# A change to a kernel

A Trainium2 kernel in raw Bass. Each change is traced through the code before it is run; then its result is given, and at the end why.

## The inputs

From the reference program:

~~~python
kernel_name = 'mk_adj_ffn_d2_adj_r2_2003b8'
~~~

The reference program's inputs, by name, type and shape:

~~~text
x: float32 [4096, 128]
adj: float32 [4096, 4096]
L0_gnn_gat_W: float32 [3, 128, 128]
L0_gnn_gat_a: float32 [3, 256, 1]
L0_gnn_edge_Wih: float32 [384, 128]
L0_gnn_edge_Whh: float32 [384, 128]
L0_gnn_edge_bih: float32 [384]
L0_gnn_edge_bhh: float32 [384]
L0_gnn_node_Wih: float32 [384, 128]
L0_gnn_node_Whh: float32 [384, 128]
L0_gnn_node_bih: float32 [384]
L0_gnn_node_bhh: float32 [384]
L0_ffn_Wr: float32 [128, 8]
L0_ffn_W1s: float32 [128, 512]
L0_ffn_b1s: float32 [512]
L0_ffn_W2s: float32 [512, 128]
L0_ffn_b2s: float32 [128]
L0_ffn_W1p: float32 [8, 128, 512]
L0_ffn_b1p: float32 [8, 512]
L0_ffn_W2p: float32 [8, 512, 128]
L0_ffn_b2p: float32 [8, 128]
L1_gnn_W1: float32 [128, 16]
L1_gnn_W2: float32 [16, 128, 128]
L1_gnn_b: float32 [16, 128]
L1_ffn_Wg: float32 [128, 8]
L1_ffn_bg: float32 [8]
L1_ffn_bias: float32 [8]
L1_ffn_W1: float32 [8, 128, 256]
L1_ffn_b1: float32 [8, 256]
L1_ffn_W2: float32 [8, 256, 128]
L1_ffn_b2: float32 [8, 128]
~~~

## The kernel

This version passes the check below. Parts that the changes do not touch are left out, as marked.

~~~python
import math
from contextlib import ExitStack
import concourse.bass as bass
from concourse import mybir
F32, BF16, FP16 = mybir.dt.float32, mybir.dt.bfloat16, mybir.dt.float16
I32, I16, F8 = mybir.dt.int32, mybir.dt.int16, mybir.dt.float8e4
BYTES = {F32: 4, BF16: 2, FP16: 2, I32: 4, I16: 2, F8: 1}
ALU = mybir.AluOpType
ACT = mybir.ActivationFunctionType
AX = mybir.AxisListType.X
ROP = bass.bass_isa.ReduceOp
ds = bass.ds
P = 128
N = 4096
NT = N // P
CH = 512
NC = N // CH
HEADS = 3
RB = 1024
NRB = N // RB
HB = 4
CW = 1024
NW = N // CW
TS = 4
AS = 4
# ... lines 26 to 31 stand in the diff
SHIFT = 713.0 / 64.0
PART = KL * HEADS
POISON = float(2.0 ** 60)
CLEAN = float(2.0 ** 40)
LN2 = math.log(2.0)
LN2_HI = 355.0 / 512.0
LN2_LO = LN2 - LN2_HI
ROUND = float(1.5 * 2 ** 23)
# ... lines 40 to 46 left out
C_ID, C_OFF, C_ONE, C_SD, C_SC, C_KK, C_PR, C_SG, C_AV, C_ST, C_END = (
# ... lines 48 to 50 left out
def build(nc, a, out):
    with ExitStack() as ctx:
# ... lines 53 to 56 left out
        def sb(name, shape, dt, kb=None):
            size = BYTES[dt] * math.prod(shape[1:])
            if kb is None:
                off = small[0]
                small[0] = (off + size + 63) // 64 * 64
                assert small[0] <= R
            else:
                off = R + int(kb * KB)
            return nc.alloc_sbuf_tensor_at(name, shape, dt, offset=off)
# ... lines 66 to 69 left out
        class Chain:
            def __init__(self, eng, s, start=0):
                self.eng, self.s, self.start, self.n = eng, s, start, 0
            def link(self, ins):
                ins.then_inc(self.s, 1)
                self.n += 1
                self.eng.wait_ge(self.s, self.start + self.n)
# ... lines 77 to 79 left out
        selD, selCf = cst[:, C_SD:C_SD + 6], cst[:, C_SC:C_SC + 6]
# ... lines 81 to 84 left out
        selC = sb("selC", [P, 6], BF16)
        dpt = sb("dpt", [P, 2 * NT * HEADS], F32)
        wm = sb("wm", [P, 2 * NT * HEADS], F32)
        lev = sb("lev", [P, KL], F32)
# ... lines 89 to 91 left out
        zero = sb("zero", [P, CH], BF16)
        xT = sb("xT", [P, N], F32, 0)
        hT = sb("hT", [P, N], F32, 16)
# ... lines 95 to 97 left out
        sqT = [sb(f"sqT{i}", [P, CH], F32, kb) for i, kb in enumerate((48, 50, 120, 122))]
# ... lines 99 to 105 left out
        uvx = sb("uvx", [P, NT, 3, 6], BF16, 193.25)
        negs = sb("negs", [P, NT], F32, 194.5)
        Pb = sb("Pb", [P, N], BF16, 144)
        zs = sb("zs", [P, NT, 18], F32, 144)
        z6 = sb("z6", [P, NT, 6], F32, 147)
# ... lines 111 to 135 stand in the diff
        Tt = [sb(f"Tt{i}", [P, HEADS + 1, 2, P], BF16, 48 + 2 * i) for i in range(AS)]
        ss = [sb(f"ss{i}", [P, HEADS, RB], BF16, 64 + 6 * i) for i in range(2)]
        ph = [sb(f"ph{i}", [P, HEADS, RB], BF16, 76 + 6 * i) for i in range(2)]
        pl = [sb(f"pl{i}", [P, HEADS, RB], BF16, 88 + 6 * i) for i in range(2)]
        KR = sb("KR", [P, HEADS, N], I16, 100)
# ... lines 141 to 148 left out
        gR = [sb(f"gR{i}", [P, CH], F32, 40 + 2 * i) for i in range(2)]
        gZ = [sb(f"gZ{i}", [P, CH], F32, 44 + 2 * i) for i in range(2)]
        gM = [sb(f"gM{i}", [P, CH], F32, 48 + 2 * i) for i in range(2)]
        gU = [sb(f"gU{i}", [P, CH], F32, 52 + 2 * i) for i in range(2)]
# ... lines 153 to 186 left out
        psum = ctx.enter_context(nc.psum_tensor("psum", [P, NC, CH], F32))
        flat = psum[:, :, :].rearrange("p b c -> p (b c)")
        hT_d = dram("hT_d", [P, N], F32)
# ... lines 190 to 198 left out
        dve_steps, dve_lv, dve_ffn0, dve_gru, dve_ffn1 = S("dve_steps", "dve_lv", "dve_ffn0", "dve_gru", "dve_ffn1")
# ... lines 200 to 207 left out
        range_l, range_g, groups_ok, frac_ok, wm_ok = S(
            "range_l", "range_g", "groups_ok", "frac_ok", "wm_ok")
        lv_cap, lv_exp, lv_w, lv_sum, lv_copied, lv_ind, lv_sel = S(
            "lv_cap", "lv_exp", "lv_w", "lv_sum", "lv_copied", "lv_ind", "lv_sel")
        ly_in, ly_mask, ly_sum, ly_diag, ly_w, ly_cap, ly_exp, lv_all, dve_ly = S(
            "ly_in", "ly_mask", "ly_sum", "ly_diag", "ly_w", "ly_cap", "ly_exp", "lv_all", "dve_ly")
        kr_ok, kr_out, den_out, den_back, rden_ok, rden_out = S(
            "kr_ok", "kr_out", "den_out", "den_back", "rden_ok", "rden_out")
        th_in, th_hi, th_lo = S("th_in", "th_hi", "th_lo")
# ... lines 217 to 241 left out
        def wide(q):
            return ds(q * CW, CW)
        block = ctx.enter_context(nc.Block())
        @block.sync
        def _(sp):
# ... lines 247 to 252 left out
            for n in range(MS, NT):
                if n == NT // 2:
                    sp.wait_ge(ln_done, 2)
                    sp.dma_start(hT_d, hT[:, :]).then_inc(spilled, 16)
# ... lines 257 to 259 left out
                sp.dma_start(diag_d.rearrange("(a b) -> a b", a=16),
                             bass.AP(adj.tensor, 0, [[256 * (N + 1), 16], [N + 1, 256]])).then_inc(x_in, 16)
            sp.wait_ge(nsign_ok, 1)
            nsign = sp.value_load(nsg[0:1, 0:1], min_val=1, max_val=2)
            with sp.If(nsign == 2):
# ... lines 265 to 281 stand in the diff
            sp.wait_ge(den_out, 16)
            sp.dma_start(den96[:, :], den_d.rearrange("i (a b) -> (i a) b", b=P)).then_inc(den_back, 16)
            sp.wait_ge(kr_out, 16)
            sp.dma_start(KR[:, :, :].rearrange("p i n -> p (i n)"),
                         kr_d.rearrange("i n -> (i n)").partition_broadcast(P)).then_inc(kr_out, 16)
            with sp.Fori(0, nsign) as sg:
                with sp.Fori(0, NT // TS) as i:
                    for s in range(TS):
                        sp.wait_ge(t_lo, sg * NT + TS * i + s + TS + 1)
                        sp.dma_start(T_d[ds((sg * NT + TS * i + s) * P, P), :],
                                     tb[s][:, :, :, :].rearrange("p h l f -> p (h l f)")).then_inc(t_out[s], 16)
            for s in range(TS):
                sp.wait_ge(t_out[s], nsign * (16 * NT // TS) + 16)
# ... lines 295 to 300 left out
            with sp.Fori(0, NRB) as rb:
                with sp.Fori(0, nsign) as sg:
                    with sp.Fori(0, NT // AS) as i:
                        for s in range(AS):
                            n = (rb * nsign + sg) * NT + AS * i + s
# ... lines 306 to 309 left out
                            sp.dma_start(Tt[s][:, :, :, :].rearrange("p h l f -> p (h l f)"),
                                         T_d[ds((sg * NT + AS * i + s) * P, P), :]).then_inc(a_in[s], 16)
# ... lines 312 to 320 left out
            def ffn_loads(k, nE, nF):
# ... lines 322 to 334 left out
                def weights(q, e):
                    sp.dma_start(mB[e][:, :], mk_d[k][e, ds(q * CW, CW)].partition_broadcast(P)).then_inc(mB_in[e // 2], 16)
# ... lines 337 to 357 left out
            with sp.Fori(1, NT // 4) as i:
                for s in range(4):
                    sp.wait_ge(l_lo, 4 * i + s - 3)
                    sp.dma_start(A4[s][:, :], adj[ds((4 * i + s) * P, P), :]).then_inc(l_in[s], 16)
# ... lines 362 to 365 left out
            sp.wait_ge(spilled, 16)
        @block.gpsimd
        def _(pool):
            pool.wait_ge(range_l, 1)
# ... lines 370 to 379 stand in the diff
                pool.wait_ge(es_out, HEADS * rb + HEADS + 1)
                for q in range(rb * RB // CH, (rb + 1) * RB // CH):
                    c = slice(q * CH, (q + 1) * CH)
                    pool.tensor_tensor(esT[:, c], esT[:, c], esP[:, 1, c], ALU.add).then_inc(es_add, 1)
                    pool.wait_ge(es_add, q + 1)
                    pool.tensor_tensor(esT[:, c], esT[:, c], esP[:, 2, c], ALU.add).then_inc(es_ok, 1)
            for rb in range(NRB):
                with pool.Fori(0, nsign) as sg:
                    for lo, hi in ((0, rb * TPB), (rb * TPB, rb * TPB + TPB), (rb * TPB + TPB, NT)):
                        if lo == hi:
                            continue
                        with pool.Fori(lo // AS, hi // AS) as i:
                            for s in range(AS):
                                n = (rb * nsign + sg) * NT + AS * i + s
                                pool.wait_ge(a_in[s], ((rb * nsign + sg) * (NT // AS) + i) * 32 + 32)
                                if lo == rb * TPB:
                                    blk = Ab[s][:, ds((AS * i + s - rb * TPB) * P, P)]
# ... lines 397 to 415 left out
            def bilinear_weights():
                pool.wait_ge(b_hi, 1)
                pool.tensor_tensor(bw2[1][:, :], bw2f[:, :], bw2[0][:, :], ALU.subtract).then_inc(b_w_lo, 1)
                pool.wait_ge(b_hi, 2)
                pool.tensor_tensor(bw1b[1][:, :], bw1[:, :], bw1b[0][:, :], ALU.subtract).then_inc(b_w_lo, 1)
# ... lines 421 to 427 left out
            def split_x(n, s):
                hi = Xb[0][:, ds(n, 1), :].rearrange("p o f -> p (o f)")
                pool.wait_ge(b_x_hi, n + 1)
                pool.tensor_tensor(Xb[1][:, ds(n, 1), :].rearrange("p o f -> p (o f)"), xf[s][:, :], hi,
                                   ALU.subtract).then_inc(b_x, 1)
# ... lines 433 to 442 left out
        def ln_scalar(act):
# ... lines 444 to 456 left out
            def turned_back(hf):
                act.wait_ge(ln_back, hf + 1)
                nc.scalar.activation(hT[:, hf * N // 2:(hf + 1) * N // 2], flat[:, hf * N // 2:(hf + 1) * N // 2],
                                     ACT.Copy).then_inc(ln_done, 1)
# ... lines 461 to 473 left out
        def lt_scalar(act, k, between=lambda: None):
            for q in range(NC):
# ... lines 476 to 478 left out
                nc.scalar.activation(sqT[q % 4][:, :], hc[:, q * CH:(q + 1) * CH],
# ... lines 480 to 484 left out
        def _(act):
            ln_scalar(act)
            act.wait_ge(nsign_ok, 1)
            nsign = act.value_load(nsg[0:1, 0:1], min_val=1, max_val=2)
            signed = act.value_load(nsg[0:1, 2:3], min_val=0, max_val=1)
            act.wait_ge(frac_ok, 1)
            nc.scalar.activation(wm[:, :], f6[:, :, :].rearrange("p s t -> p (s t)"), ACT.Exp).then_inc(wm_ok, 1)
# ... lines 492 to 509 stand in the diff
                with act.Fori(0, NT // TS) as i:
                    for s in range(TS):
                        n = sg * NT + TS * i + s
                        act.wait_ge(t_mul, n + TS + 1)
                        act.wait_ge(t_out[s], (sg * (NT // TS) + i) * 16 + 16)
                        nc.scalar.activation(tb[s][:, :, 0, :], tf[s][:, :, :], ACT.Copy).then_inc(t_hi, 1)
            act.sem_inc(a_relu, 1)
            def weigh(rb, m, s):
                t = AU * m + s
                n = rb * nsign * NT + t
# ... lines 520 to 526 stand in the diff
                    nc.scalar.activation(Ab[s % AS][:, :], Ab[s % AS][:, :], ACT.Relu,
                                         scale=sgnT[:, ds(t, 1)]).then_inc(a_relu, 1)
                act.wait_ge(a_relu, signed * (n + 1) + 1)
                act.wait_ge(a_prep, n + 1)
                act.wait_ge(a_mm, n + 1)
                nc.scalar.activation(Ahi[s % AS][:, :], Ab[s % AS][:, :], ACT.Copy).then_inc(a_hi, 1)
            def evacuate(rb):
                act.wait_ge(a_mm, (rb + 1) * nsign * NT + AS)
                nc.scalar.activation(nsT[:, rb * RB:(rb + 1) * RB], flat[:, HEADS * RB:], ACT.Copy).then_inc(ns_out, 1)
                nc.scalar.activation(esP[:, 2, rb * RB:(rb + 1) * RB], flat[:, 2 * RB:HEADS * RB],
                                     ACT.Copy).then_inc(ns_out, 1)
# ... lines 538 to 547 left out
            def gates(n, s):
                act.wait_ge(g_ps, n + 1)
                act.wait_ge(g_new, n + 1)
                nc.scalar.activation(gR[s][:, :], psum[:, 4 * s, :], ACT.Sigmoid,
                                     bias=gbr[:, s, 0:1]).then_inc(g_gate, 1)
                nc.scalar.activation(gZ[s][:, :], psum[:, 4 * s + 1, :], ACT.Sigmoid,
                                     bias=gbr[:, s, 1:2]).then_inc(g_gate, 1)
            def candidate(n, s):
                act.wait_ge(g_nin, n + 3)
                nc.scalar.activation(gM[s][:, :], gM[s][:, :], ACT.Tanh, bias=gruB[:, 2 * s, 2:3]).then_inc(g_tanh, 1)
# ... lines 558 to 565 left out
            def ffn_weights(k, nE, nF):
                act.wait_ge(r_in, 96 * (k + 1))
                for i in range(2):
                    nc.scalar.activation(fW[i][0][:, 0:nE * nF * P], fWs[i][:, 0:nE * nF * P],
                                         ACT.Copy).then_inc(fw_hi, 1)
            def ffn_scalar(k, nE, nF, func):
                for q in range(NC):
                    act.wait_ge(ln_done, 3 + NC * 2 * k + q)
                    nc.scalar.activation(hTp[0][:, q * CH:(q + 1) * CH], hT[:, q * CH:(q + 1) * CH],
                                         ACT.Copy).then_inc(fh_hi, 1)
                act.sem_inc(act_done[k], 2)
                ring, hold = (9, 8)[k], (3, 4)[k]
                def high(q, j):
                    act.wait_ge(act_done[k], q * (nE * nF) + 2 + j + 1)
                    act.wait_ge(down_done[k], q * nE + (j - ring) // nF + hold + 1)
                    nc.scalar.activation(hidp[j % ring][:, 0, :], hid[j % HB][:, :],
                                         ACT.Copy).then_inc(hid_hi[k], 1)
                def hidden(q, j):
                    act.wait_ge(hid_lo[k], q * (nE * nF) + j + 1)
                    act.wait_ge(up_done[k], q * (nE * nF) + j + 1)
                    nc.scalar.activation(hid[j % HB][:, :], flat[:, j % 2 * CW:j % 2 * CW + CW], func,
                                         bias=fB1[:, j:j + 1]).then_inc(act_done[k], 1)
# ... lines 588 to 594 left out
                nc.scalar.activation(rs[:, 3, :], rs[:, 2, :], ACT.Exp).then_inc(r_exp, 1)
                for b in range(4):
                    act.wait_ge(r_tr, 4 * k + b + 1)
                    half = N // 2 + b % 2 * (N // 4)
                    nc.scalar.activation(mk8[:, b * N // 4:(b + 1) * N // 4], flat[0:NE, half:half + N // 4],
                                         ACT.Copy).then_inc(r_mk8, 1)
# ... lines 601 to 612 left out
            nc.scalar.activation(bw2[0][:, :], bw2f[:, :], ACT.Copy).then_inc(b_hi, 1)
            nc.scalar.activation(bw1b[0][:, :], bw1[:, :], ACT.Copy).then_inc(b_hi, 1)
            for q in range(NC):
                act.wait_ge(ln_done, 3 + NC + q)
                nc.scalar.activation(h3b[0][:, q * CH:(q + 1) * CH], hT[:, q * CH:(q + 1) * CH],
                                     ACT.Copy).then_inc(b_hi, 1)
            act.wait_ge(b_node_ok, 1)
            act.sem_inc(b_prod_a, 2)
            def scaled_products(n, s):
                act.wait_ge(b_ps, n + 1)
                act.wait_ge(b_half, n + 1)
                for k in range(K1 // 2):
                    last = nc.scalar.activation(
                        prod[s][:, :, k], psum[:, 4 * s + k // 4, k % 4 * P:k % 4 * P + P], ACT.Copy,
                        scale=nodek[:, ds(n, 1), k:k + 1].rearrange("p o k -> p (o k)"))
                last.then_inc(b_prod_a, 1)
            def high_x(n, s):
                act.wait_ge(b_sum, n + 3)
                nc.scalar.activation(Xb[0][:, ds(n, 1), :].rearrange("p o f -> p (o f)"), xf[s][:, :],
                                     ACT.Copy).then_inc(b_x_hi, 1)
# ... lines 633 to 641 left out
            with act.Fori(0, NT // 4) as i:
                for s in range(4):
                    act.wait_ge(l_in[s], i * 16 + 16)
                    act.wait_ge(l_mm, 4 * i + s + 1)
                    nc.scalar.activation(A4hi[s][:, :], A4[s][:, :], ACT.Copy).then_inc(l_hi, 1)
# ... lines 647 to 658 left out
        def lt_tensor(pe, k):
# ... lines 660 to 667 left out
            for q in range(NC):
                pe.wait_ge(lt_squared, NC * k + q + 1)
                for t in range(4):
                    last = nc.tensor.matmul(psum[:, 0, 4 * q + t:4 * q + t + 1], sqT[q % 4][:, t * P:(t + 1) * P],
                                            mean[:, 0:1], start=(q == 0 and t == 0), stop=True,
                                            skip_group_check=True)
# ... lines 674 to 681 left out
        def _(pe):
# ... lines 683 to 698 left out
            for b in range(2):
                nc.tensor.matmul(psum[:, b, 0:288], zero[:, 0:P], zero[:, 0:288], start=True, stop=False,
                                 skip_group_check=True)
            def sums(mask, uv, done):
                for t in range(NT):
                    last = nc.tensor.matmul(psum[:, t // 16, 18 * (t % 16):18 * (t % 16) + 18],
                                            mask(t * P, P), uv,
                                            start=False, stop=False, skip_group_check=True)
# ... lines 707 to 717 left out
            with pe.If(nsign == 2):
                with pe.Fori(0, NT) as t:
                    pe.wait_ge(x_mask, t + 2)
                    sums(lambda c, w: Pb[:, c:c + w], uvx[:, ds(t, 1), :, :].rearrange("p o a b -> p (o a b)"), x_sum)
            pe.wait_ge(groups_ok, 1)
            groups = pe.value_load(nsg[0:1, 1:2], min_val=1, max_val=1 << 20)
            def levels(mask, w, done):
                for q in range(NC):
                    last = nc.tensor.matmul(psum[:, q, :], w,
                                            mask(q * CH, CH), start=False, stop=False,
# ... lines 728 to 739 stand in the diff
                        pe.wait_ge(ly_mask, g * NT + t + 2)
# ... lines 741 to 756 stand in the diff
                    pe.wait_ge(t_lo, n + 1)
                    pe.wait_ge(t_mul, n + 1)
                    nc.tensor.transpose(psum[:, s, HEADS * P:], hT[:, t * P:(t + 1) * P], ident)
                    for w, (x, y) in enumerate(((0, 0), (0, 1), (1, 0))):
                        last = nc.tensor.matmul(psum[:, s, 0:HEADS * P], hTs[x][:, t * P:(t + 1) * P],
                                                gwb[y][:, :], start=(w == 0), stop=(w == 2))
                    last.then_inc(t_ps, 1)
            pe.sem_inc(a_mm, AS)
            pe.wait_ge(t_lo, nsign * NT + TS)
# ... lines 766 to 872 left out
            for t in range(NT):
# ... lines 874 to 876 left out
                for w, (x, y) in enumerate(((0, 0), (0, 1), (1, 0))):
                    last = nc.tensor.matmul(psum[:, 0, K1 * t:K1 * t + K1], h3b[x][:, t * P:(t + 1) * P],
                                            bw1b[y][:, :], start=(t == 0 and w == 0), stop=True,
                                            skip_group_check=True)
# ... lines 881 to 898 left out
            for q in range(NC):
                nc.tensor.matmul(psum[:, q, :], wb[:, :], hT[:, q * CH:(q + 1) * CH], start=True, stop=False,
                                 skip_group_check=True)
            pe.wait_ge(b_x, NT + 2)
            pe.sem_inc(l_mm, 4)
            with pe.Fori(0, NT // 4) as i:
                for s in range(4):
# ... lines 906 to 908 left out
                    for w, mv in ((0, A4hi), (0, A4lo), (1, A4hi)):
                        for q in range(NC):
                            last = nc.tensor.matmul(psum[:, q, :], Xb[w][:, ds(n, 1), :].rearrange("p o f -> p (o f)"),
                                                    mv[s][:, q * CH:(q + 1) * CH], start=False, stop=False,
                                                    skip_group_check=True)
# ... lines 914 to 917 left out
        def _(dve):
# ... lines 919 to 934 left out
            def ln_vector():
                def centred(hf):
# ... lines 937 to 941 left out
                    V.tensor_tensor(hn[:, t, :], ps, stat[:, 1, t].unsqueeze(2).to_broadcast([P, 16, P]),
                                    ALU.subtract).then_inc(ln_centred, 1)
# ... lines 944 to 967 left out
            def low_weights(k, nE, nF):
                for i in range(2):
                    dve.wait_ge(fw_hi, 2 * k + i + 1)
                    V.tensor_tensor(fW[i][1][:, 0:nE * nF * P], fWs[i][:, 0:nE * nF * P],
                                    fW[i][0][:, 0:nE * nF * P], ALU.subtract).then_inc(f_lo, 1)
            def lt_vector(k, between=lambda: None):
                for q in range(NC):
                    xq = slice(q * CH, (q + 1) * CH)
                    dve.wait_ge(lt_mean, NC * k + q + 1)
                    V.tensor_tensor(hc[:, xq], xT[:, xq], psum[:, q, :], ALU.subtract).then_inc(lt_centred, 1)
# ... lines 978 to 981 left out
                inverse_root(slice(0, NT)).then_inc(ln_normed, 1)
                for q in range(NC):
                    xq = slice(q * CH, (q + 1) * CH)
                    dve.wait_ge(ln_back, 3 + NC * k + q)
                    V.tensor_tensor(hT[:, xq], hc[:, xq], psum[:, q, :], ALU.mult).then_inc(ln_done, 1)
# ... lines 987 to 1023 left out
            with dve.If(nsign == 2):
                with dve.Fori(0, NT) as t:
# ... lines 1026 to 1030 left out
                    V.tensor_scalar(Pb[:, :], Ar[0][:, :], 0.0, None, ALU.is_lt).then_inc(x_mask, 1)
# ... lines 1032 to 1038 left out
            for sg in range(2):
                e3 = e6[:, sg, :].rearrange("p (t h) -> p t h", h=HEADS)
                c.link(V.scalar_tensor_tensor(out=e3, in0=z4[:, :, sg, :], scalar=SLOPE, in1=z4[:, :, sg, :],
# ... lines 1042 to 1045 left out
            c.link(V.tensor_scalar(q6[:, :, :], e6[:, :, :], 1.0 / LN2, None, ALU.mult))
            c.link(V.tensor_scalar(q6[:, :, :], q6[:, :, :], ROUND, None, ALU.add))
            c.link(V.tensor_scalar(q6[:, :, :], q6[:, :, :], -ROUND, None, ALU.add))
            c.link(V.scalar_tensor_tensor(out=f6[:, :, :], in0=q6[:, :, :], scalar=-LN2_HI, in1=e6[:, :, :],
                                          op0=ALU.mult, op1=ALU.add))
            V.scalar_tensor_tensor(out=f6[:, :, :], in0=q6[:, :, :], scalar=-LN2_LO, in1=f6[:, :, :],
                                   op0=ALU.mult, op1=ALU.add).then_inc(frac_ok, 1)
# ... lines 1053 to 1055 left out
            for sg in range(2):
                d3 = dpt[:, sg * NT * HEADS:(sg + 1) * NT * HEADS].rearrange("p (t h) -> p t h", h=HEADS)
                c.link(V.tensor_tensor(d3, q6[:, sg, :].rearrange("p (t h) -> p t h", h=HEADS),
                                       sm[:, 3:6].unsqueeze(1).to_broadcast([P, NT, HEADS]), ALU.subtract))
            c.link(V.tensor_scalar(dpt[:, :], dpt[:, :], 1.0 / LEVEL, None, ALU.mult))
            c.link(V.tensor_reduce(sm[:, 8:9], dpt[:, :], AX, ALU.min))
            V.tensor_scalar(sm[:, 6:7], sm[:, 8:9], -1.0, None, ALU.mult).then_inc(range_l, 1)
            dve.wait_ge(range_g, 2)
# ... lines 1064 to 1100 stand in the diff
                        V.tensor_tensor(blk, blk, offd, ALU.mult).then_inc(ly_diag, 1)
# ... lines 1102 to 1127 stand in the diff
                def scaled(t, s):
                    dve.wait_ge(t_ps, sg * NT + t + 1)
                    dve.wait_ge(t_lo, sg * NT + t + 1)
                    V.scalar_tensor_tensor(
                        out=tf[s][:, :, :], in0=psum[:, s, :].rearrange("p (h f) -> p h f", f=P),
                        scalar=sgn[:, ds(sg, 1)],
                        in1=wm4[:, ds(sg * NT + t, 1), :].rearrange("p o h -> p (o h)").unsqueeze(2)
                        .to_broadcast([P, HEADS + 1, P]),
                        op0=ALU.mult, op1=ALU.mult).then_inc(t_mul, 1)
                def low(t, s):
                    dve.wait_ge(t_hi, sg * NT + t + 1)
                    V.tensor_tensor(tb[s][:, :, 1, :], tf[s][:, :, :], tb[s][:, :, 0, :],
                                    ALU.subtract).then_inc(t_lo, 1)
                scaled(0, 0)
                with dve.Fori(0, NT // TS - 1) as i:
                    for s in range(TS):
                        scaled(TS * i + s + 1, (s + 1) % TS)
                        low(TS * i + s, s)
                for s in range(TS):
                    if s < TS - 1:
                        scaled(NT - TS + s + 1, s + 1)
                    low(NT - TS + s, s)
# ... lines 1150 to 1157 left out
            def weighted_parts(rb, m, s):
# ... lines 1159 to 1161 left out
                V.tensor_tensor(Alo[s % AS][:, :], Ab[s % AS][:, :], Ahi[s % AS][:, :], ALU.subtract).then_inc(a_lo, 1)
                dve.wait_ge(a_s, n + 1)
                dve.wait_ge(a_mm, n + 3)
                V.tensor_tensor(ph[s % 2][:, :, :], ss[s % 2][:, :, :],
                                Ahi[s % AS][:, :].unsqueeze(1).to_broadcast([P, HEADS, RB]), ALU.mult).then_inc(a_ph, 1)
                dve.wait_ge(a_lo, n + AS + 1)
                V.tensor_tensor(pl[s % 2][:, :, :], ss[s % 2][:, :, :],
                                Alo[s % AS][:, :].unsqueeze(1).to_broadcast([P, HEADS, RB]), ALU.mult).then_inc(a_pl, 1)
# ... lines 1170 to 1216 left out
            def ffn_vector(k, nE, nF):
# ... lines 1218 to 1222 left out
                for q in range(NC):
                    c_q = slice(q * CH, (q + 1) * CH)
                    dve.wait_ge(fh_hi, NC * k + q + 1)
                    V.tensor_tensor(hTp[1][:, c_q], hT[:, c_q], hTp[0][:, c_q], ALU.subtract).then_inc(f_lo, 1)
                dve.wait_ge(r_ps, k + 1)
                ps = psum[:, 0, 0:NT * NE].rearrange("p (t e) -> p t e", e=NE)
                V.tensor_tensor(lg[:, :, :], ps, rb2[:, 0, :].unsqueeze(1).to_broadcast(T), ALU.add).then_inc(r_sel, 1)
# ... lines 1230 to 1242 left out
                V.tensor_tensor(rs[:, 2, :], rs[:, 1, :], rs[:, 0, :], ALU.subtract).then_inc(r_sel, 1)
# ... lines 1244 to 1250 left out
                def high(q, e):
# ... lines 1252 to 1255 left out
                    def lo(j):
# ... lines 1257 to 1262 left out
                        V.tensor_tensor(hidp[j % ring][:, 1, :], hid[j % HB][:, :], hidp[j % ring][:, 0, :],
                                        ALU.subtract).then_inc(hid_lo[k], 1)
# ... lines 1265 to 1269 left out
                def weighted(q, e, f):
                    xq, p = xT[:, wide(q)], e - (nE - NE)
                    if p >= 0 and p % 2 == 0:
                        dve.wait_ge(mB_in[p // 2], (k * NW + q + 1) * 32)
                    dve.wait_ge(down_done[k], q * nE + hold + e + 1)
                    y = flat[:, (2 + e % 2) * CW:(3 + e % 2) * CW]
                    if p < 0:
                        f.link(V.scalar_tensor_tensor(out=xq, in0=y, scalar=fB2[:, e:e + 1], in1=xq,
                                                      op0=ALU.add, op1=ALU.add))
                    else:
                        f.link(V.scalar_tensor_tensor(out=yT[e % 2][:, :], in0=y, scalar=fB2[:, e:e + 1],
                                                      in1=mB[p][:, :], op0=ALU.add, op1=ALU.mult))
                        f.link(V.tensor_tensor(xq, xq, yT[e % 2][:, :], ALU.add))
                    dve.sem_inc(y_used[k], 1)
                def chunk(q, more):
                    f = Chain(dve, fsem, q * per)
# ... lines 1286 to 1298 left out
            for q in range(NC):
                c_q = slice(q * CH, (q + 1) * CH)
                dve.wait_ge(b_hi, q + 3)
                V.tensor_tensor(h3b[1][:, c_q], hT[:, c_q], h3b[0][:, c_q], ALU.subtract).then_inc(b_split, 1)
# ... lines 1303 to 1307 left out
            def products(n, s):
                dve.wait_ge(b_ps, n + 1)
                dve.wait_ge(b_half, n + 1)
                V.tensor_tensor(prod[s][:, :, K1 // 2:].rearrange("p f k -> p k f"),
                                psum[:, 4 * s + 2:4 * s + 4, :].rearrange("p b (k f) -> p (b k) f", f=P),
                                nodek[:, ds(n, 1), K1 // 2:].rearrange("p o k -> p (o k)").unsqueeze(2)
                                .to_broadcast([P, K1 // 2, P]), ALU.mult).then_inc(b_prod_d, 1)
# ... lines 1315 to 1328 left out
            with dve.Fori(0, NT // 4) as i:
                for s in range(4):
                    dve.wait_ge(l_hi, 4 * i + s + 1)
                    dve.wait_ge(l_mm, 4 * i + s + 1)
                    V.tensor_tensor(A4lo[s][:, :], A4[s][:, :], A4hi[s][:, :], ALU.subtract).then_inc(l_lo, 1)
# ... lines 1334 to 1341 left out
def kernel(**inputs):
# ... lines 1343 to 1358 left out
    for h in range(HEADS):
        for part in range(2):
            rows = slice(part * PART + h * KL, part * PART + (h + 1) * KL)
# ... lines 1362 to 1406 left out
~~~

## The check

Each version is built for the chip and then run in the instruction-level simulator with its race detector on. The run must end, and the outputs must be finite and agree with the reference within bounds. A version can fail by a data race, a semaphore race, a deadlock, NaN or inf, wrong values, a read of memory that it has not written, or a refusal by the build. The simulator fills memory that was never written with NaN and refuses most reads of bytes that still belong to an earlier tile.

## Change 1, to the kernel above

~~~diff
--- before.py
+++ after.py
@@ -26,6 +26,7 @@
 AU = 8
 MS = 4
 TPB = RB // P
+QT = 8
 LEVEL = 64
 KL = 21
 STEP = 55.5
@@ -111,25 +112,26 @@
         e6 = sb("e6", [P, 2, NT * HEADS], F32, 148)
         q6 = sb("q6", [P, 2, NT * HEADS], F32, 149)
         f6 = sb("f6", [P, 2, NT * HEADS], F32, 150)
-        lvU = sb("lvU", [P, NT * HEADS, KL], F32, 144)
-        lvE = sb("lvE", [P, NT * HEADS, KL], F32, 152)
-        lvW = sb("lvW", [P, NT * HEADS, KL], F32, 160)
-        lvP = sb("lvP", [P, NT * HEADS, KL], F32, 168)
+        lvU = sb("lvU", [P, QT * HEADS, KL], F32, 144)
+        lvW = sb("lvW", [P, QT * HEADS, KL], F32, 146)
+        lvE = [sb(f"lvE{i}", [P, QT * HEADS, KL], F32, 148 + 2 * i) for i in range(2)]
+        lvP = [sb(f"lvP{i}", [P, QT * HEADS, KL], F32, 152 + 2 * i) for i in range(2)]
+        rem = sb("rem", [P, 2 * NT * HEADS], F32, 144)
         lw = sb("lw", [P, NT, P], BF16, 176)
-        lsum = sb("lsum", [P, N], F32, 144)
-        lind = sb("lind", [P, N], BF16, 160)
+        lsr = [sb(f"lsr{i}", [P, CH], F32, 144 + 2 * i) for i in range(4)]
+        lir = [sb(f"lir{i}", [P, CH], BF16, 152 + i) for i in range(4)]
         acc6 = sb("acc6", [6, N], F32, 184)
         kr16 = sb("kr16", [6, N], I16, 144)
         den96 = sb("den96", [96, P], F32, 152)
-        cls = sb("cls", [P, 2 * NT * HEADS], F32, 164)
-        rem = sb("rem", [P, 2 * NT * HEADS], F32, 165)
-        pow2 = sb("pow2", [P, 2 * NT * HEADS], BF16, 166)
-        gw = sb("gw", [P, HEADS * P], F32, 168)
-        gwb = [sb(f"gwb{i}", [P, HEADS * P], BF16, 169.5 + .75 * i) for i in range(2)]
-        hTs = [sb(f"hTs{i}", [P, N], BF16, 32 + 8 * i) for i in range(2)]
-        wm4 = sb("wm4", [P, 2 * NT, HEADS + 1], F32, 180)
+        pow2 = sb("pow2", [P, 2 * NT * HEADS], BF16, 159)
+        cls = sb("cls", [P, 2 * NT * HEADS], F32, 200)
+        wm4 = sb("wm4", [P, 2 * NT, HEADS + 1], F32, 200.75)
+        hT2 = sb("hT2", [P, N], F32, 128)
+        gw = sb("gw", [P, HEADS * P], F32, 156)
+        gwb = [sb(f"gwb{i}", [P, HEADS * P], BF16, 157.5 + .75 * i) for i in range(2)]
+        hTs = [sb(f"hTs{i}", [P, N], BF16, 160 + 8 * i) for i in range(2)]
         tf = [sb(f"tf{i}", [P, HEADS + 1, P], F32, 124 + 2 * i) for i in range(TS)]
-        tb = [sb(f"tb{i}", [P, HEADS + 1, 2, P], BF16, 172 + 2 * i) for i in range(TS)]
+        tb = [sb(f"tb{i}", [P, HEADS + 1, 2, P], BF16, 132 + 2 * i) for i in range(TS)]
         Ab = [sb(f"Ab{i}", [P, RB], F32, 4 * i) for i in range(AS)]
         Ahi = [sb(f"Ahi{i}", [P, RB], BF16, 32 + 2 * i) for i in range(AS)]
         Alo = [sb(f"Alo{i}", [P, RB], BF16, 40 + 2 * i) for i in range(AS)]
@@ -265,17 +267,20 @@
                 with sp.Fori(0, NT) as t:
                     sp.wait_ge(x_mask, t + 1)
                     sp.dma_start(Ar[0][:, :], adj[ds(t * P, P), :]).then_inc(x_in2, 16)
+            sp.wait_ge(frac_ok, 1)
+            sp.dma_start(hT2[:, :], hT_d).then_inc(th_in, 16)
+            sp.dma_start(gw[:, :], a["gatW"]).then_inc(th_in, 16)
             sp.wait_ge(groups_ok, 1)
             groups = sp.value_load(nsg[0:1, 1:2], min_val=1, max_val=1 << 20)
             with sp.If(nsign == 2):
+                sp.wait_ge(th_lo, 2)
                 with sp.Fori(0, groups) as g:
                     with sp.Fori(0, NT) as t:
-                        sp.wait_ge(ly_w, g + 1)
+                        sp.wait_ge(ly_w, 4 * g + 4)
                         sp.wait_ge(ly_mask, g * NT + t + 1)
                         sp.dma_start(Ar[0][:, :], adj[ds(t * P, P), :]).then_inc(ly_in, 16)
             sp.wait_ge(lv_all, groups)
             sp.dma_start(hT[:, :], hT_d).then_inc(th_in, 16)
-            sp.dma_start(gw[:, :], a["gatW"]).then_inc(th_in, 16)
             sp.wait_ge(kr_ok, 1)
             sp.dma_start(den_d, acc6[3:6, :]).then_inc(den_out, 16)
             sp.dma_start(kr_d, kr16[0:3, :]).then_inc(kr_out, 16)
@@ -370,10 +375,15 @@
             pool.partition_all_reduce(sm[:, 3:6], sm[:, 0:3], P, ROP.max).then_inc(range_g, 1)
             pool.wait_ge(range_l, 2)
             pool.partition_all_reduce(sm[:, 7:8], sm[:, 6:7], P, ROP.max).then_inc(range_g, 1)
+            pool.memset(acc6[:, :], 0.0).then_inc(range_g, 1)
+            pool.wait_ge(th_in, 32)
+            pool.wait_ge(lv_w, NT // QT)
+            pool.tensor_copy(gwb[0][:, :], gw[:, :]).then_inc(th_hi, 1)
             pool.wait_ge(th_hi, 1)
             pool.tensor_tensor(gwb[1][:, :], gw[:, :], gwb[0][:, :], ALU.subtract).then_inc(th_lo, 1)
+            pool.tensor_copy(hTs[0][:, :], hT2[:, :]).then_inc(th_hi, 1)
             pool.wait_ge(th_hi, 2)
-            pool.tensor_tensor(hTs[1][:, :], hT[:, :], hTs[0][:, :], ALU.subtract).then_inc(th_lo, 1)
+            pool.tensor_tensor(hTs[1][:, :], hT2[:, :], hTs[0][:, :], ALU.subtract).then_inc(th_lo, 1)
             pool.wait_ge(nsign_ok, 1)
             nsign = pool.value_load(nsg[0:1, 0:1], min_val=1, max_val=2)
             def head_sums(rb):
@@ -492,18 +502,21 @@
             act.wait_ge(groups_ok, 1)
             groups = act.value_load(nsg[0:1, 1:2], min_val=1, max_val=1 << 20)
             with act.Fori(0, groups) as g:
-                act.wait_ge(lv_cap, g + 1)
-                nc.scalar.activation(lvE[:, :, :], lvE[:, :, :], ACT.Exp, scale=LEVEL * LN2).then_inc(lv_exp, 1)
+                def exponent(sign_cap, sign_exp):
+                    for k in range(NT // QT):
+                        act.wait_ge(sign_cap, 4 * g + k + 1)
+                        nc.scalar.activation(lvE[k % 2][:, :, :], lvE[k % 2][:, :, :], ACT.Exp,
+                                             scale=LEVEL * LN2).then_inc(sign_exp, 1)
+                exponent(lv_cap, lv_exp)
+                act.wait_ge(frac_ok, g + 2)
+                nc.scalar.activation(pow2[:, :], rem[:, :], ACT.Exp, scale=LEVEL * LN2).then_inc(wm_ok, 1)
                 with act.If(nsign == 2):
-                    act.wait_ge(ly_cap, g + 1)
-                    nc.scalar.activation(lvE[:, :, :], lvE[:, :, :], ACT.Exp, scale=LEVEL * LN2).then_inc(ly_exp, 1)
+                    exponent(ly_cap, ly_exp)
                 act.wait_ge(lv_all, g + 1)
-                nc.scalar.activation(lsum[:, 0:N // 2], flat[:, 0:N // 2], ACT.Copy).then_inc(lv_copied, 1)
-            act.wait_ge(frac_ok, 2)
-            nc.scalar.activation(pow2[:, :], rem[:, :], ACT.Exp, scale=LEVEL * LN2).then_inc(wm_ok, 1)
-            act.wait_ge(th_in, 32)
-            nc.scalar.activation(gwb[0][:, :], gw[:, :], ACT.Copy).then_inc(th_hi, 1)
-            nc.scalar.activation(hTs[0][:, :], hT[:, :], ACT.Copy).then_inc(th_hi, 1)
+                for q in range(NC):
+                    if q >= 4:
+                        act.wait_ge(lv_sel, NC * g + q - 3)
+                    nc.scalar.activation(lsr[q % 4][:, :], psum[:, q, :], ACT.Copy).then_inc(lv_copied, 1)
             for s in range(TS):
                 act.sem_inc(t_out[s], 16)
             with act.Fori(0, nsign) as sg:
@@ -520,7 +533,7 @@
                 act.wait_ge(a_pl, n + 1)
                 for h in range(HEADS):
                     last = nc.scalar.activation(ss[s % 2][:, h, :], KR[:, h, rb * RB:(rb + 1) * RB], ACT.Sigmoid,
-                                                scale=STEP, bias=dpt[:, ds(t * HEADS + h, 1)])
+                                                scale=STEP, bias=cls[:, ds(t * HEADS + h, 1)])
                 last.then_inc(a_s, 1)
                 with act.If(nsign == 2):
                     act.wait_ge(a_prep, n + 1)
@@ -728,12 +741,15 @@
                                             skip_group_check=True)
                 last.then_inc(done, 1)
             with pe.Fori(0, groups) as g:
-                pe.wait_ge(lv_w, g + 1)
-                pe.wait_ge(lv_ind, 3 * g + 1)
+                pe.wait_ge(lv_ind, 24 * g + 1)
                 for q in range(NC):
                     nc.tensor.matmul(psum[:, q, :], zero[:, 0:P], zero[:, :], start=True, stop=False,
                                      skip_group_check=True)
                 for t in range(NT):
+                    if t % QT == 0:
+                        pe.wait_ge(lv_w, 4 * g + t // QT + 1)
+                        nc.tensor.matmul(psum[:, 0, 0:1], zero[:, 0:P], zero[:, 0:1], start=False, stop=False,
+                                         skip_group_check=True)
                     levels(lambda c, w: keep[:, t * N + c:t * N + c + w], lw[:, t, :], lv_sum)
                 with pe.If(nsign == 2):
                     with pe.Fori(0, NT) as t:
@@ -741,16 +757,15 @@
                         levels(lambda c, w: Pb[:, c:c + w], lw[:, ds(t, 1), :].rearrange("p o c -> p (o c)"), ly_sum)
                 nc.tensor.matmul(psum[:, 0, 0:1], zero[:, 0:P], zero[:, 0:1], start=False, stop=False,
                                  skip_group_check=True).then_inc(lv_all, 1)
-                pe.wait_ge(lv_ind, 3 * g + 3)
-                pe.wait_ge(lv_copied, g + 1)
                 for q in range(NC):
-                    nc.tensor.matmul(psum[0:6, q, :], selC[:, :], lind[:, q * CH:(q + 1) * CH], start=True,
-                                     stop=False)
-                    last = nc.tensor.matmul(psum[0:6, q, :], selD, lsum[:, q * CH:(q + 1) * CH], start=False,
-                                            stop=True)
-                last.then_inc(lv_sel, 1)
-            pe.wait_ge(kr_ok, 1)
+                    pe.wait_ge(lv_ind, 24 * g + (3 * q + 2 if q else 3))
+                    nc.tensor.matmul(psum[0:6, q, :], selC[:, :], lir[q % 4][:, :], start=True, stop=False)
+                    nc.tensor.matmul(psum[0:6, q, :], selD, lsr[q % 4][:, :], start=False,
+                                     stop=True).then_inc(lv_sel, 1)
+            pe.wait_ge(lv_ind, 24 * groups + 1)
+            nc.tensor.matmul(psum[:, 0, 0:1], zero[:, 0:P], zero[:, 0:1], start=True, stop=True)
             pe.wait_ge(th_lo, 2)
+            pe.wait_ge(th_in, 48)
             with pe.Fori(0, nsign) as sg:
                 for t in range(NT):
                     n, s = sg * NT + t, t % TS
@@ -1064,37 +1079,59 @@
             c.link(V.tensor_scalar(sm[:, 13:14], sm[:, 7:8], 1.0 / KL, 0.51, ALU.mult, ALU.add))
             c.link(V.tensor_scalar(sm[:, 13:14], sm[:, 13:14], 1.0, None, ALU.max))
             c.link(V.tensor_copy(lev[:, :], kk))
-            c.link(V.memset(acc6[:, :], 0.0))
             c.link(V.memset(lw[:, :, 2 * PART:P], 0.0))
             V.tensor_copy(nsg[:, 1:2], sm[:, 13:14]).then_inc(groups_ok, 1)
             dve.wait_ge(groups_ok, 1)
             dve.wait_ge(wm_ok, 1)
             groups = dve.value_load(nsg[0:1, 1:2], min_val=1, max_val=1 << 20)
-            LVSTEPS = 8
+            LVSTEPS = 30
             dve.sem_inc(ly_mask, 1)
             dve.sem_inc(lv_ind, 1)
-            def level_weights(l, sg, cap, exp, nexp, last):
-                dp = dpt[:, sg * NT * HEADS:(sg + 1) * NT * HEADS].unsqueeze(2).to_broadcast([P, NT * HEADS, KL])
-                w = wm[:, sg * NT * HEADS:(sg + 1) * NT * HEADS].unsqueeze(2).to_broadcast([P, NT * HEADS, KL])
-                lb = lev[:, :].unsqueeze(1).to_broadcast([P, NT * HEADS, KL])
-                l.link(V.tensor_tensor(lvU[:, :, :], dp, lb, ALU.add))
-                V.tensor_scalar(lvE[:, :, :], lvU[:, :, :], 0.0, None, ALU.min).then_inc(cap, 1)
-                l.link(V.tensor_scalar(lvP[:, :, :], lvU[:, :, :], 0.0, POISON, ALU.is_gt, ALU.mult))
-                dve.wait_ge(exp, nexp)
-                l.link(V.tensor_tensor(lvW[:, :, :], lvE[:, :, :], w, ALU.mult))
-                l.link(V.tensor_tensor(lvW[:, :, :], lvW[:, :, :], lvP[:, :, :], ALU.add))
-                W = lvW[:, :, :].rearrange("p (t h) k -> p t (h k)", h=HEADS)
-                U = lvU[:, :, :].rearrange("p (t h) k -> p t (h k)", h=HEADS)
-                PZ = lvP[:, :, :].rearrange("p (t h) k -> p t (h k)", h=HEADS)
-                l.link(V.tensor_copy(lw[:, :, 0:PART], W))
-                l.link(V.tensor_tensor(U, W, lw[:, :, 0:PART], ALU.subtract))
-                V.tensor_tensor(lw[:, :, PART:2 * PART], U, PZ, ALU.add).then_inc(last, 1)
+            def level_weights(l, sg, g, cap, exp, last):
+                rows = QT * HEADS
+                wide = [P, rows, KL]
+                def bounded(k):
+                    th = slice(sg * NT * HEADS + k * rows, sg * NT * HEADS + (k + 1) * rows)
+                    l.link(V.tensor_tensor(lvU[:, :, :], dpt[:, th].unsqueeze(2).to_broadcast(wide),
+                                           lev[:, :].unsqueeze(1).to_broadcast(wide), ALU.add))
+                    V.tensor_scalar(lvE[k % 2][:, :, :], lvU[:, :, :], 0.0, None, ALU.min).then_inc(cap, 1)
+                    l.link(V.tensor_scalar(lvP[k % 2][:, :, :], lvU[:, :, :], 0.0, POISON, ALU.is_gt, ALU.mult))
+                    dve.wait_ge(cap, 4 * g + k + 1)
+                def weighted(k):
+                    th = slice(sg * NT * HEADS + k * rows, sg * NT * HEADS + (k + 1) * rows)
+                    high = lw[:, QT * k:QT * k + QT, 0:PART]
+                    dve.wait_ge(exp, 4 * g + k + 1)
+                    if k:
+                        dve.wait_ge(last, 4 * g + k)
+                    l.link(V.tensor_tensor(lvW[:, :, :], lvE[k % 2][:, :, :],
+                                           wm[:, th].unsqueeze(2).to_broadcast(wide), ALU.mult))
+                    l.link(V.tensor_tensor(lvW[:, :, :], lvW[:, :, :], lvP[k % 2][:, :, :], ALU.add))
+                    W = lvW[:, :, :].rearrange("p (t h) k -> p t (h k)", h=HEADS)
+                    PZ = lvP[k % 2][:, :, :].rearrange("p (t h) k -> p t (h k)", h=HEADS)
+                    l.link(V.tensor_copy(high, W))
+                    l.link(V.tensor_tensor(W, W, high, ALU.subtract))
+                    V.tensor_tensor(lw[:, QT * k:QT * k + QT, PART:2 * PART], W, PZ, ALU.add).then_inc(last, 1)
+                bounded(0)
+                for k in range(NT // QT):
+                    if k + 1 < NT // QT:
+                        bounded(k + 1)
+                    weighted(k)
             with dve.Fori(0, groups) as g:
                 l = Chain(dve, dve_lv, g * LVSTEPS)
-                level_weights(l, 0, lv_cap, lv_exp, g + 1, lv_w)
+                level_weights(l, 0, g, lv_cap, lv_exp, lv_w)
+                dve.wait_ge(lv_w, 4 * g + 4)
+                l.link(V.tensor_scalar(cls[:, :], dpt[:, :], 63.0 / 128.0, ROUND, ALU.add, ALU.add))
+                l.link(V.tensor_scalar(cls[:, :], cls[:, :], -ROUND, None, ALU.add))
+                V.tensor_tensor(rem[:, :], dpt[:, :], cls[:, :], ALU.subtract).then_inc(frac_ok, 1)
+                dve.wait_ge(wm_ok, g + 2)
+                l.link(V.tensor_scalar(cls[:, :], cls[:, :], STEP, SHIFT, ALU.mult, ALU.add))
+                l.link(V.memset(wm4[:, :, :], 1.0))
+                V.tensor_tensor(wm4[:, :, 0:HEADS], wm[:, :].rearrange("p (t h) -> p t h", h=HEADS),
+                                pow2[:, :].rearrange("p (t h) -> p t h", h=HEADS), ALU.mult).then_inc(dve_lv, 1)
+                l.n += 1
                 with dve.If(nsign == 2):
                     dve.wait_ge(lv_sum, (g + 1) * NT)
-                    level_weights(Chain(dve, dve_ly, g * 6), 1, ly_cap, ly_exp, g + 1, ly_w)
+                    level_weights(Chain(dve, dve_ly, g * 24), 1, g, ly_cap, ly_exp, ly_w)
                     with dve.Fori(0, NT) as t:
                         blk = Ar[0][:, ds(t * P, P)]
                         dve.wait_ge(ly_in, (g * NT + t) * 16 + 16)
@@ -1102,26 +1139,25 @@
                         dve.wait_ge(ly_diag, g * NT + t + 1)
                         dve.wait_ge(ly_sum, g * NT + t + 1)
                         V.tensor_scalar(Pb[:, :], Ar[0][:, :], 0.0, None, ALU.is_lt).then_inc(ly_mask, 1)
-                dve.wait_ge(lv_all, g + 1)
-                l.link(V.tensor_copy(lsum[:, N // 2:], flat[:, N // 2:]))
                 l.link(V.tensor_scalar(lev[:, :], lev[:, :], float(KL), None, ALU.add))
-                dve.wait_ge(lv_copied, g + 1)
-                V.tensor_scalar(lind[:, :], lsum[:, :], CLEAN, None, ALU.is_lt).then_inc(lv_ind, 1)
-                V.scalar_tensor_tensor(out=lsum[:, :], in0=lsum[:, :], scalar=CLEAN, in1=lsum[:, :],
-                                       op0=ALU.is_lt, op1=ALU.mult).then_inc(lv_ind, 1)
-                dve.wait_ge(lv_sel, g + 1)
-                V.tensor_tensor(acc6[:, :], acc6[:, :], flat[0:6, :], ALU.add).then_inc(lv_ind, 1)
-                dve.wait_ge(lv_ind, 3 * g + 4)
+                dve.wait_ge(range_g, 3)
+                def cleaned(q):
+                    dve.wait_ge(lv_copied, NC * g + q + 1)
+                    V.tensor_scalar(lir[q % 4][:, :], lsr[q % 4][:, :], CLEAN, None, ALU.is_lt).then_inc(lv_ind, 1)
+                    V.scalar_tensor_tensor(out=lsr[q % 4][:, :], in0=lsr[q % 4][:, :], scalar=CLEAN,
+                                           in1=lsr[q % 4][:, :], op0=ALU.is_lt, op1=ALU.mult).then_inc(lv_ind, 1)
+                def gathered(q):
+                    c_q = slice(q * CH, (q + 1) * CH)
+                    dve.wait_ge(lv_sel, NC * g + q + 1)
+                    V.tensor_tensor(acc6[:, c_q], acc6[:, c_q], psum[0:6, q, :], ALU.add).then_inc(lv_ind, 1)
+                cleaned(0)
+                for q in range(1, NC):
+                    cleaned(q)
+                    gathered(q - 1)
+                gathered(NC - 1)
+                dve.wait_ge(lv_ind, 24 * g + 25)
                 assert l.n == LVSTEPS, l.n
             V.tensor_scalar(kr16[:, :], acc6[:, :], -1.0, 30000.0, ALU.add, ALU.min).then_inc(kr_ok, 1)
-            c.link(V.tensor_scalar(cls[:, :], dpt[:, :], 63.0 / 128.0, ROUND, ALU.add, ALU.add))
-            c.link(V.tensor_scalar(cls[:, :], cls[:, :], -ROUND, None, ALU.add))
-            V.tensor_tensor(rem[:, :], dpt[:, :], cls[:, :], ALU.subtract).then_inc(frac_ok, 1)
-            dve.wait_ge(wm_ok, 2)
-            c.link(V.tensor_scalar(dpt[:, :], cls[:, :], STEP, SHIFT, ALU.mult, ALU.add))
-            c.link(V.memset(wm4[:, :, :], 1.0))
-            c.link(V.tensor_tensor(wm4[:, :, 0:HEADS], wm[:, :].rearrange("p (t h) -> p t h", h=HEADS),
-                                   pow2[:, :].rearrange("p (t h) -> p t h", h=HEADS), ALU.mult))
             dve.sem_inc(t_lo, TS)
             dve.sem_inc(t_mul, TS)
             with dve.Fori(0, nsign) as sg:
~~~

### Trace

1. The hunks in order.
 - `QT = 8` is new.
 - `lvU`, `lvW`, `lvE[2]`, `lvP[2]` shrink to 24 rows at 144..156. `rem` moves to 144, `lsr[4]` is at 144..152, `lir[4]` at 152..156, `gw` at 156, `gwb` at 157.5, `pow2` at 159, `hTs` at 160..176, `hT2` at 128..144, `tb` at 132..140, `cls` at 200, `wm4` at 200.75.
 - SP loads `hT2` and `gw` after `frac_ok` 1. A third `th_in` increment comes with `hT`. The signed branch waits `th_lo` 2.
 - Pool clears `acc6` and makes both parts of `gwb` and `hTs`.
 - ACT takes quarter exponents, `pow2` inside the loop, and eight bank copies. The later bias becomes `cls`.
 - PE waits per quarter, selects per bank, and waits `th_in` 48.
 - DVE gets the quarter pipeline, 30 chained steps, and a per-bank cleaning ring.

2. Sizes. A quarter tile has 8*3*21*4 = 2016 bytes, inside its 2 KiB slot. `rem`, `cls` are 64*3*4 = 768 bytes. `wm4` is 64*4*4 = 1024 bytes and ends at 201.75. `cls` ends exactly where `wm4` starts, and `acc6` ends at 200. The value of R and the other residents near 200 are left out, so no total can be formed. `gw` takes 1536 bytes to 157.5, each `gwb` 768 bytes to 159, and `pow2` 384 bytes to 159.375. These do not collide.

3. Does the DVE count hold? Each `bounded` links twice and each `weighted` four times: 4*6 = 24. Two `cls` links, the STEP link, the memset and the manual increment give 29; `lev` gives 30, equal to `LVSTEPS`. The signed chain starts at `g * 24` and makes 24. The unlinked `wm4` write is covered by the `lev` link, which waits for 30g+30.

4. Quarter ring. The order is b0, b1, w0, b2, w1, b3, w2, w3. b2 rewrites `lvE[0]` after w0 read it in a linked instruction. `lvP[0]` is last read in w0's final add, then the linked `lvU` add of b2 stands between that read and the new write on the same ordered engine. Each bounded waits `cap` 4g+k+1 before `lvU` can be rewritten. ACT waits the same values and raises `lv_exp` to 4g+4 at the end. The in-place `W - high` follows a linked copy. The first `lvE[1]` write covers `f6` at 150, but DVE already waited `wm_ok` 1, which ACT raises after reading `f6`.

5. `rem` covers `lvU`. DVE waits `lv_w` 4g+4 and both `cls` links first. ACT waits `frac_ok` g+2: initial 1 plus one per group gives 2 for g=0. `wm_ok` likewise begins at 1 and becomes 2. Signed weights rewrite `lvU` only after DVE waited `wm_ok` g+2. In the unsigned case ACT itself reads `rem` before copying into `lsr[0]`. Recomputing `cls` from unchanged `dpt` every group gives the same value; its later bias reader follows DVE through `t_mul`.

6. PE weights. At t=0, 8, 16, 24 it waits `lv_w` 4g+1 through 4g+4, and w(k) fills tiles 8k..8k+7. The one-column zero matmul adds zero with `start=False`. In the next group, could `lw` be overwritten while read? DVE passes the prior group's `lv_sel`, which follows all level matmuls on PE. Signed `lw` writes wait `lv_sum` (g+1)*NT. This route is ordered.

7. Bank clearing no longer waits `lv_w`. Its first wait is `lv_ind` 1, raised after DVE passed its own preceding work and `wm_ok`. In later groups it waits 24g+1. DVE has then read all selected banks, and ACT has copied them because cleaning waited `lv_copied`.

8. The cleaning ring: starting at 24g+1, `cleaned(0)` reaches +3, `cleaned(1)` +5, `gathered(0)` +6, `cleaned(2)` +8. PE demands 3, 5, 8 and, for q=7, 23. Cleaning q=7 yields 23, the last gather 25, equal to the next base. ACT at q=4 waits `lv_sel` 8g+1, so `lsr[0]` is free; DVE reaches `lir[0]` at q=4 only through ACT's copy after that wait. At q=7 ACT waits 8g+4. No cycle forms: select 0 needs only `cleaned(0)`. PE starts bank q after ACT copied it; DVE then reads it after `lv_sel`, while the others use other banks. The PSUM page's collision rule is kept.

9. Signed aliasing. `Pb` spans 144..152. SP waits `ly_w` 4g+4 before supplying a block, and DVE writes `Pb` after that data. PE reads follow `ly_mask`, and ACT's ring writes follow `lv_all`. Old `Pb` reads are complete before the next `lvU`. SP waits `th_lo` 2 before the signed `Ar[0]` loads, which protects `hT2` if they share space; the address of `Ar` is left out.

10. Pool. `acc6` is cleared with `range_g` 3, and DVE waits 3 before gathering. The clear follows `range_l` 2, late in DVE's setup. `uvx` and `negs` lie inside it; `uvx` feeds the finished sums, while the readers of `negs` are left out. The copies use SBUF only, legal for GpSimd. `gwb[1]` waits `th_hi` 1 and `hTs[1]` waits 2. `tf[2]`, `tf[3]` and `tb` cover `hT2`, but T matmuls wait `th_lo` 2, `scaled` waits `t_ps`, and ACT waits `t_mul`. Does the early hT2 load see `hT_d` written? The spill precedes it, but the wait ahead of reuse of hT's bytes is left out.

11. `th_in`: Pool waits 32 for the `hT2` and `gw` DMAs; the third, `sp.dma_start(hT[:, :], hT_d)`, raises it to 48. In signed operation `th_lo` 2 orders that third issue after Pool's wait. For nsign 1 and groups 1, SP waits only `lv_all` 1. That needs `lv_w` and `lv_ind` but not Pool's wait. So no printed line strictly orders the third increments after the wait. The DMA page of the Trainium skill warns that increments of DMAs in flight on one semaphore can mix. In time, the third issue comes after all quarter exponents and 32*8 level matmuls, far longer than 2 MiB takes to load, so a run would observe the intended pair. Whether the detector objects depends on branch and rule. It remains an open possibility, not a certain fault.

12. PE's T stage drops `kr_ok` but waits `lv_ind` 24*groups+1, `th_lo` 2 and `th_in` 48. DVE has read banks 0..3 by then. `kr16` over the ring, and `den96` over `lir`, follow the final gather. `hT` and `KR` loads follow the last `lv_all`, hence the last mask reads. The Pool's wait on `lv_w` 4 does not depend on PE or SP's signed loads, so `th_lo` causes no deadlock.

13. Weighing. Counts, rings and aliases close. The riskiest printed new access is ACT's `lsr` write over the weight buffers and `Pb`, closed by `act.wait_ge(lv_all, g + 1)`. The remaining doubt is the shared `th_in` in the unsigned path, a semaphore race if the detector demands strict ordering, and the unseen neighbours at 200. A pass is the forecast, with C next.

Verdict before the run: it passes the check (chance of passing: 60 in 100).

### Result

The version failed with a semaphore race.

~~~text
SemaphoreRace: SP (I-385) increments semaphore 165:th_in from 32 to 48 and is not ordered after Pool (I-903)'s wait for it >= 32, which can be met by SP (I-334) (incremented it to 16), SP (I-335) (incremented it to 32) and also by SP (I-335) (incremented it to 32) and this update: on hardware the wait may pass after either.
~~~

## Trying a fix

Step 11 found this: SP (I-385) is the `hT` load taking `th_in` from 32 to 48, and Pool (I-903) waits for 32, meant for I-334 (`hT2`) and I-335 (`gw`). SP must see 32 before issuing the third load, which orders it after both counted increments.

~~~diff
--- before.py
+++ after.py
@@ -281,4 +281,5 @@
                         sp.dma_start(Ar[0][:, :], adj[ds(t * P, P), :]).then_inc(ly_in, 16)
             sp.wait_ge(lv_all, groups)
+            sp.wait_ge(th_in, 32)
             sp.dma_start(hT[:, :], hT_d).then_inc(th_in, 16)
             sp.wait_ge(kr_ok, 1)
~~~

With SP past `th_in` 32, both earlier loads have landed before the third is issued, so its increment cannot stand in for either. The two loads need nothing that SP does later, so no cycle forms, and PE's wait for 48 still counts all three. No space or chain total changes. What remains is a second fault hidden behind the first, likely in the T stage or at aliases whose neighbours are left out, which keeps the forecast short of certain. Chance of passing: 77 in 100.

The patched version failed with a data race.

~~~text
RaceCondition: Single-core race (core 0)
WRITE(lsr0_93) without proper synchronization with prior op READ(rem_91) which is Activation instruction #44, but this WRITE is only synchronized with Activation instructions through #43.
Prior Instruction I-1781 : ACT Activation wait:S[frac_ok]>=R[Activation_tmp_1778] out=[dt.bfloat16@pow2_104_set:[[192, 128], [1, 192]]] in=[dt.float32@rem_91_set:[[192, 128], [1, 192]], 0, 44.3614195558365, 0] func=ActivationFunctionType.Exp  update:S[wm_ok]++1
Current Instruction I-1797 : ACT Activation wait:S[lv_all]>=R[Activation_tmp_1793] out=[dt.float32@lsr0_93_set:[[512, 128], [1, 512]]] in=[dt.float32@psum_set:[[4096, 128], [1, 512]], 0, 1, 0] func=ActivationFunctionType.Copy  update:S[lv_copied]++1
~~~

### A second try, on top of the first

The first try held: the `th_in` message is gone, and a fault it hid now shows. ACT I-1797 copies `psum` bank 0 into `lsr[0]`, at 144 to 146, over `rem`, at 144 to 144.75, which ACT I-1781 reads for `pow2`. The write is synchronised with ACT instructions only through 43, and that read is 44. Step 5 rested on ACT's own order, but issue order is not completion. The wait for `lv_all` g+1 reaches back to `lv_exp` through DVE's `lv_w` and PE, not to `wm_ok`, which only DVE waits for. Moving `rem` to 144 and the `pow2` activation into the group loop, ahead of the `lsr` copy, set it off. ACT must wait for its own `wm_ok`: 1 comes from `wm`, then one per group, hence g+2. `lsr[1]` to `lsr[3]` start above `rem`, and their `lvE` reads are covered by `lv_exp`.

~~~diff
--- before.py
+++ after.py
@@ -515,4 +515,5 @@
                     exponent(ly_cap, ly_exp)
                 act.wait_ge(lv_all, g + 1)
+                act.wait_ge(wm_ok, g + 2)
                 for q in range(NC):
                     if q >= 4:
~~~

The value g+2 is reached only when the `pow2` activation of the same group has completed, so its read of `rem` precedes the copy. That activation waits for `frac_ok` alone, which DVE raises before any `lsr` work, so no cycle forms. No total changes. The signed branch was already ordered through DVE. A further unsynchronised alias in the selection or T stage may still show, since the run has only just reached the first bank copy. Chance of passing: 75 in 100.

The patched version passed the check.

The runs confirm both waits together: the first removed the `th_in` message, and the second let the version pass, though it was not run on a chip. The patch cures both faults and gives up ACT copying bank 0 while `pow2` may be unfinished. Neither "must" is the only way: SP could wait for `th_lo` 2, and `rem` could stand clear of `lsr[0]`. "Their `lvE` reads" does not fit `lsr[1]`, which covers `lvW`.

## Why change 1 failed

The message and the settled rule for counted waits decide the first fault: a further increment is safe when it is ordered after the wait, or after the increments which that wait counted. The unsigned path gave the third `th_in` increment neither order. Before the change `th_in` had two increments in all, so 32 needed both.

The second fault falls under another rule: a write over bytes that an earlier compute instruction reads must be ordered after that instruction's completion, by a wait or an explicit drain, or by a chain of waits that reaches it, on the same engine too. Before the change `pow2` was made after the group loop, and `rem` at 165 lay clear of `lsum` at 144 to 160.

A chip may be harmed by the first: the DMA page of the Trainium skill says that DMAs in flight on one semaphore can fill each other's count. The long work between the issues makes stale `hT2` improbable (not run). For the second, the run shows only that the check asks for the edge: ACT takes its instructions in order, and whether its copy could overtake the read of `rem` on a chip was not tried.

The trace in hindsight. Step 11 found the first fault and then set it aside. It wrote that "no printed line strictly orders the third increments after the wait", but went on that "a run would observe the intended pair", resting on the length of the quarter exponents and 32*8 level matmuls. Elapsed time cannot stand in for an ordering edge. Step 13 repeated the error by calling this "the remaining doubt" and forecasting a pass.

Step 5 missed the second fault. It said "In the unsigned case ACT itself reads `rem` before copying into `lsr[0]`" and took that order of issue for safety. Step 13 then called the `lsr` write "closed by `act.wait_ge(lv_all, g + 1)`", without checking whether `lv_all` carries the completion of the `pow2` activation. It does not in the unsigned case; the patched version takes that edge from `wm_ok`. The recounts of 30 and 24 chained steps and of `lv_ind` 25 agree with the code.

To carry over. When a change adds another DMA increment to a semaphore that already has a waiter for a lower count, check that every branch orders the new issue after that wait or after the increments it counts. A wait inside `If(nsign == 2)` does not serve the other branch, and long work in between is not an ordering. Where two tiles share bytes, one engine's own order of issue between compute instructions, TensorE's matmuls apart, is not one either: look for a wait or an explicit drain, or a chain of waits, that reaches the reader's completion.
